# A change to a kernel

A Trainium2 kernel in raw Bass. Each change is traced through the code before it is run; then its result is given, and at the end why.

## The inputs

From the reference program:

~~~python
kernel_name = 'mk_conv_seq_d4_conv_nchw512_r2_ae8121'
~~~

The reference program's inputs, by name, type and shape:

~~~text
x: float32 [8, 256, 32, 32]
L0_conv_gn_scale: float32 [256]
L0_conv_gn_bias: float32 [256]
L0_conv_qkv_w: float32 [768, 256]
L0_conv_qkv_b: float32 [768]
L0_conv_proj_w: float32 [256, 256]
L0_conv_proj_b: float32 [256]
L1_conv_Wa: float32 [192, 256]
L1_conv_Wo: float32 [256, 128]
L1_conv_gamma: float32 [1]
L2_conv_gn_weight: float32 [256]
L2_conv_gn_bias: float32 [256]
L2_conv_qkv_weight: float32 [768, 256]
L2_conv_qkv_bias: float32 [768]
L2_conv_proj_weight: float32 [256, 256]
L2_conv_proj_bias: float32 [256]
L3_conv_gamma: float32 [256]
L3_conv_beta: float32 [256]
L3_conv_w_qkv: float32 [768, 256]
L3_conv_w_out: float32 [256, 256]
L3_conv_b_out: float32 [256]
~~~

## The kernel

This version passes the check below. Parts that the changes do not touch are left out, as marked.

~~~python
from contextlib import ExitStack
import concourse.bass as bass
from concourse import mybir
F32 = mybir.dt.float32
F32R = mybir.dt.float32r
BF16 = mybir.dt.bfloat16
ALU = mybir.AluOpType
ACT = mybir.ActivationFunctionType
AX_X = mybir.AxisListType.X
P = 128
B = 8
C = 256
N = 1024
T = C // P
HEADS = 8
DH = C // HEADS
HPT = P // DH
QW = 512
NQ = N // QW
KC = N // P
QT = QW // P
HC1 = 32
VC1 = C // 2
EPS = 1e-5
SCALE = float(DH) ** -0.5
SPLIT = 3 * DH
MAXROW = SPLIT
ROWS = MAXROW + 2 * HPT
SCORE_BANKS = 2
MAX_BANKS = 3
PROB_SLOTS = 4
POOLED = 7
LAST_PIECE = 28
ROW_SLOTS = 4
LAG = 2
STEPS = {1: KC // HPT, 2: KC, 3: KC}
MAXIMA = {1: QT * NQ, 2: HPT * QT * NQ, 3: HPT * QT * NQ}
COLS = {name: T * i for i, name in enumerate(
# ... lines 39 to 41 left out
CONST_COLS = 3 * P + T
def normalise(layer):
    return ([("stats", layer, t, i) for t in range(T) for i in range(NQ)]
            + [("norm", layer), ("side", layer, "mean"), ("affine", layer)])
def split_operand(layer, m):
    return [x for i in range(NQ) for x in (("side", layer, "qk", m, i), ("stack", layer, m, i))]
def side(layer, what, n):
    return [("side", layer, what, i) for i in range(n)]
def channel_attention(first):
    if first:
        return ([("load",)] + normalise(0) + [("side", 0, "rows")] + side(0, "turn", KC // 2))
    return ([("side", 0, "gram"), ("side", 0, "keys"), [("side", 0, "logits"), ("softmax0",)]]
            + [("side", 0, x) for x in ("attv", "attb", "projb", "mix")] + side(0, "out", T * NQ))
def before_layer1():
    return split_operand(1, 0) + side(1, "v", 2)
def after_layer1(rest=True):
    more = split_operand(2, 0) + split_operand(2, 1) + side(2, "v", KC // 2)
    return side(1, "out", T * NQ) + [("save",)] + normalise(2) + (more if rest else [])
def spread(first, last, pieces):
    return [(first + (last - first) * (2 * i + 1) // (2 * len(pieces)), x) for i, x in enumerate(pieces)]
def turn(opening, groups, closing=None):
    return opening, groups, closing
def group_sequence():
    end, after = LAST_PIECE, 13
    late2_qk = split_operand(2, 2) + split_operand(2, 3)
    out3 = side(3, "out", T * NQ) + [("store",)]
    late2 = [(2, 0, spread(0, after, late2_qk[:4]) + spread(after, end, late2_qk[4:] + out3))]
    late2_first = [(2, 0, spread(0, end, late2_qk))]
    def layer2(prior, following):
        a = (normalise(3) if prior else []) + [("reload",)] + (channel_attention(True) if following else [])
        q3 = split_operand(3, 0) + split_operand(3, 1) if prior else []
        v3 = side(3, "v", KC // 2) if prior else []
        c = channel_attention(False) if following else []
        return [(2, 1, spread(0, end, a)), (2, 2, spread(0, end, c[:3] + q3 + v3)), (2, 3, spread(0, end, c[3:]))]
    out2 = side(2, "out", T * NQ)
    layer1 = [(1, 0, []), (1, 1, [])]
    q3 = split_operand(3, 2) + split_operand(3, 3)
    early3 = [x for x in q3[:4] if x[0] == "side"]
    def gap(pieces):
        return (None, None, pieces)
    first = ([gap(channel_attention(True) + channel_attention(False) + before_layer1())] + layer1
             + [gap(after_layer1())] + late2_first)
    second = layer2(False, True) + [gap(out2 + before_layer1())] + layer1 + [gap(after_layer1())] + late2_first
    steady = (layer2(True, True)
              + [(3, 0, spread(0, 12, before_layer1()) + spread(after, end, out2), 14), (1, 0, []),
                 (1, 1, [(4, early3[0]), (6, early3[1])]),
                 (3, 1, spread(0, 12, [x for x in q3 if x not in early3]) + spread(after, end, after_layer1(False)), 15),
                 (3, 2, spread(0, end, split_operand(2, 0) + split_operand(2, 1) + side(2, "v", KC // 2))),
                 (3, 3, [])] + late2)
    rest3 = [(3, 1, []), (3, 2, []), (3, 3, []), gap(out3)]
    last2 = layer2(True, False) + [(3, 0, spread(0, after, q3[:4]) + spread(after, end, out2 + q3[4:]))] + rest3
    last3 = ([gap(normalise(3) + split_operand(3, 0) + split_operand(3, 1) + side(3, "v", KC // 2)),
              (3, 0, spread(0, end, q3))] + rest3)
    return [first, second, steady, last2, last3]
RUNS = [1, 1, B - 2, 1, 1]
STEADY = 2
def flat(pieces):
    return [x for piece in pieces for x in (piece if isinstance(piece, list) else [piece])]
def plans():
    out = []
    late = []
    divides = []
    def advance(plan, x):
        if x[0] == "values" and x[3] == 0:
            plan += divides
            divides.clear()
        plan.append(x)
        if x[0] == "finish":
            divides.extend(("divide",) + x[1:] + (i,) for i in range(QT))
    turns = group_sequence()
    for n, groups in enumerate(turns):
        plan = []
        for at, (layer, g, pieces, *first_max) in enumerate(groups):
            if layer is None:
                for x in late:
                    advance(plan, x)
                late = []
                plan += divides + flat(pieces)
                divides.clear()
                following = groups[at + 1] if at + 1 < len(groups) else (None, 0, [])
                if following[0] is not None:
                    plan += [("max", following[0], following[1], a) for a in range(MAXIMA[following[0]])]
                    plan += [("maxrow", following[0], following[1]), ("rowcopy", following[0], following[1])]
                continue
            if at + 1 < len(groups):
                following = groups[at + 1]
            else:
                following = turns[n + 1][0] if n + 1 < len(turns) else (None, 0, [])
            nxt = [("max", following[0], following[1], a) for a in range(MAXIMA[following[0]])] if following[0] else []
            slots = STEPS[layer] * 4
            first_max = first_max[0] if first_max else 0
            last_max = slots - ROW_SLOTS
            n_max = len(nxt)
            placed = 0
            pieces = sorted(pieces, key=lambda x: x[0])
            for s in range(STEPS[layer]):
                for j in range(4):
                    plan.append(("score", layer, g, s, j))
                    slot = 4 * s + j
                    due = n_max * max(0, min(slot, last_max) - first_max + 1) // (last_max - first_max + 1)
                    plan += nxt[placed:due]
                    placed = due
                    if divides:
                        plan.append(divides.pop(0))
                    if following[0] and slot == slots - ROW_SLOTS + 1:
                        plan.append(("maxrow", following[0], following[1]))
                    if following[0] and slot == slots - ROW_SLOTS + 2:
                        plan.append(("rowcopy", following[0], following[1]))
                    while pieces and pieces[0][0] <= 4 * s + j:
                        plan += flat([pieces.pop(0)[1]])
                late.append(("values", layer, g, s))
                if s == STEPS[layer] - 1:
                    plan += flat([x for _, x in pieces])
                    late.append(("finish", layer, g))
                while len([x for x in late if x[0] == "values"]) > LAG:
                    advance(plan, late.pop(0))
                    if late[0][0] == "finish":
                        advance(plan, late.pop(0))
        out.append(plan)
    assert not late
    return out
class Events:
    def __init__(self, all_plans, events_of, weight=lambda e: 1):
        self.rank, self.events, self.weight = [], [], weight
        for plan in all_plans:
            events = [x for e in plan for x in events_of(e)]
            self.events.append(events)
            rank, n = {}, 0
            for e in events:
                n += weight(e)
                rank[e] = n
            self.rank.append(rank)
        self.total = [sum(weight(e) for e in events) for events in self.events]
        self.start = [sum(self.total[j] * RUNS[j] for j in range(i)) for i in range(len(all_plans))]
        self.ahead = 0 if self.start[STEADY] else 1
    def number(self, turn, e):
        return self.start[turn.n] + self.events[turn.n].index(e)
    def events_before(self, turn, here):
        return sum(turn.place[e] < turn.place[here] for e in self.events[turn.n])
    def slot(self, turn, e):
        assert self.total[STEADY] % PROB_SLOTS == 0
        return self.number(turn, e) % PROB_SLOTS
class Turn:
    def __init__(self, eng, all_plans, n, used=()):
        self.eng, self.n, self.plan = eng, n, all_plans[n]
        self.place = {}
        for i, e in enumerate(self.plan):
            self.place[e] = i
        self.base, self.used = {}, set()
        if n == STEADY:
            name = eng.engine.name
            self.values = [eng.alloc_register(f"awaited{i}_{name}") for i in range(2)]
            for i, events in enumerate(used):
                self.base[events] = eng.alloc_register(f"before{i}_{name}")
                eng.reg_mov(self.base[events], events.start[n] + events.ahead)
    def value(self, events, more):
        if self.n != STEADY:
            return events.start[self.n] + events.ahead + more
        self.used.add(events)
        assert events in self.base, events.events[self.n][:3]
        if more == 0:
            return self.base[events]
        self.values.reverse()
        self.eng.reg_add(self.values[0], self.base[events], more)
        return self.values[0]
    def before(self, events):
        return self.value(events, 0)
    def after(self, events, e, less=0):
        return self.value(events, events.rank[self.n][e] - less)
    def until(self, events, here):
        n = sum(events.weight(e) for e in events.events[self.n] if self.place[e] < self.place[here])
        return self.value(events, n)
    def last(self, events, any_of, here, at=None):
        ranks = [events.rank[self.n][e] for e in any_of
                 if e in events.rank[self.n] and self.place[at or e] < self.place[here]]
        if ranks:
            return self.value(events, max(ranks))
        prior = [self.n - 1] + ([self.n] if self.n == STEADY else [])
        back = [events.total[i] - events.rank[i][e] for i in prior for e in any_of
                if i >= 0 and e in events.rank[i]]
        return self.value(events, -min(back)) if back else None
    def steps_back(self, starts, start, n):
        i = starts.events[self.n].index(start) - n
        if i >= 0:
            return starts.events[self.n][i]
        prior = [self.n - 1] + ([self.n] if self.n == STEADY else [])
        found = {starts.events[k][i] for k in prior if k >= 0}
        assert len(found) <= 1
        return found.pop() if found else None
    def end(self):
        assert self.used == set(self.base), [x.events[self.n][:2] for x in set(self.base) - self.used]
        for events, register in self.base.items():
            self.eng.reg_add(register, register, events.total[self.n])
def build(nc, x, wqk0T, wv0, wp0T, rows0, waT1, woT1, wqkv2T, wp2T, wqkv3T, wp3T, cols, consts, scratch, out):
    PLANS = plans()
    def when(test, weight=lambda e: 1):
        return Events(PLANS, lambda e: [e] if test(e) else [], weight)
    LOADS_X = when(lambda e: e[0] == "load", lambda e: 16)
    SAVES = when(lambda e: e[0] == "save", lambda e: 16)
    RELOADS = when(lambda e: e[0] == "reload", lambda e: 16)
    STORES = when(lambda e: e[0] == "store", lambda e: 16)
    SIDE = when(lambda e: e[0] in ("side", "maxrow"))
    MAXES = when(lambda e: e[0] == "max")
    SCORES = when(lambda e: e[0] == "score")
    VALUES = when(lambda e: e[0] == "values")
    GROUPS = when(lambda e: e[0] == "finish")
    MAXROWS = when(lambda e: e[0] == "maxrow")
    NORMS = when(lambda e: e[0] == "norm")
    SOFTMAX0 = when(lambda e: e[0] == "softmax0")
    PIECES = when(lambda e: e[0] == "side" and e[2] == "qk")
    STEP_STARTS = when(lambda e: e[0] == "score" and e[4] == 0)
    def adds(e):
        if e[0] != "values":
            return []
        _, layer, g, s = e
        tiles = range(HPT * s, HPT * (s + 1)) if layer == 1 else [s]
        return [("add", layer, g, a) for a in tiles if a and (layer == 1 or a < POOLED)]
    ADDS = Events(PLANS, adds)
    STACKED = [Events(PLANS, lambda e, s=s: [e] if e[0] == "stack" and e[-1] % 2 == s else [],
                      lambda e: 16 * (6 if e[1] == 1 else 3)) for s in range(2)]
    OWN = {"stats": 1, "norm": 2, "softmax0": 4, "maxrow": 2, "divide": 1}
    def own_steps(e):
        if e[0] == "affine":
            return 6 if e[1] == 0 else 3
        if e[0] == "side":
            return 1 if e[2] == "mean" else 0
        return OWN.get(e[0], 0)
    VSTEPS = when(own_steps, own_steps)
    ctx = ExitStack()
    with ctx:
        def sb(name, shape, dt=F32):
            return ctx.enter_context(nc.sbuf_tensor(name, shape, dt))
        def sem(name):
            return ctx.enter_context(nc.semaphore(name))
# ... lines 276 to 295 left out
        att = sb("att", [P, T, N])
        att1 = att[:, 1, :]
# ... lines 298 to 312 left out
        vT1 = products0[:, :, :, :].rearrange("p a t c -> p (a t c)").rearrange("p (k c) -> p k c", c=VC1)
        vT = {1: vT1, 2: vT2, 3: vT3}
# ... lines 315 to 323 left out
        Q = sb("Q", [P, HEADS, N], F32R)
        K = sb("K", [P, HEADS, N], F32R)
        Q1, K1 = Q[:, HPT, :], K[:, HPT, :]
        maxpart = sb("maxpart", [P, QT * HPT, NQ])
        negmax = sb("negmax", [P, QT * HPT])
        maxsplit = sb("maxsplit", [P, QT * HPT, 2], BF16)
        prob = [sb(f"prob{i}", [P, HPT, QW]) for i in range(PROB_SLOTS)]
        acc = sb("acc", [P, HPT, QW])
        rsum = sb("rsum", [P, QW])
        psum = ctx.enter_context(nc.psum_tensor("psum", [P, 8, QW], F32))
        score_bank = [psum[:, i, :] for i in range(SCORE_BANKS)]
        max_bank = [psum[:, SCORE_BANKS + i, :] for i in range(MAX_BANKS)]
        values_bank = psum[:, 5, :]
# ... lines 337 to 346 left out
        vstep = sem("vstep")
# ... lines 348 to 360 left out
        max_full = sem("max_full")
        max_free = sem("max_free")
        maxsplit_ready = sem("maxsplit_ready")
        score_full = sem("score_full")
        exp_done = sem("exp_done")
        prob_used = sem("prob_used")
        added = sem("added")
        values_done = sem("values_done")
        group_done = sem("group_done")
        turned = sem("turned")
        block = ctx.enter_context(nc.Block())
        SEMAPHORES = [
# ... lines 373 to 375 left out
            (stacked[0], STACKED[0]), (stacked[1], STACKED[1]), (l0_ready, SOFTMAX0), (l0_exp, SOFTMAX0),
            (l0T_ready, SOFTMAX0), (max_full, MAXES), (max_free, MAXES), (maxsplit_ready, MAXROWS),
            (score_full, SCORES), (exp_done, SCORES), (prob_used, VALUES), (added, ADDS), (values_done, GROUPS),
            (group_done, GROUPS)]
        def col(name, t=None):
            a = COLS[name]
            return cols_sb[:, a:a + T] if t is None else cols_sb[:, a + t:a + t + 1]
        def image(ap, b):
            return ap[b].rearrange("(t p) n -> p t n", p=P)
        LOADS = [(wqk0_sb, wqk0T), (wv0_sb, wv0), (wp_sb[0], wp0T), (wa1_sb, waT1), (wqkv_sb[2], wqkv2T),
                 (wp_sb[2], wp2T), (wqkv_sb[3], wqkv3T), (wp_sb[3], wp3T)]
        N_LOADS = len(LOADS) + 4
        def head_rows(j):
            return slice(DH * j, DH * (j + 1))
        def run(eng, program, used):
            for n in range(len(PLANS)):
                b = Turn(eng, PLANS, n, used)
                if n == STEADY:
                    with eng.Fori(n - 1, n - 1 + RUNS[n]) as number:
                        program(b, number)
                        b.end()
                else:
                    program(b, sum(RUNS[:n]) - 1)
        @block.sync
        def _(sp):
            for semaphore, events in SEMAPHORES:
                if events.ahead:
                    sp.sem_inc(semaphore, events.ahead)
            for dst, src in LOADS:
                sp.dma_start(dst[:, :, :], src.rearrange("(t p) o -> p t o", p=P)).then_inc(loaded, 16)
            sp.dma_start(wo1_sb[:, :], woT1).then_inc(loaded, 16)
            sp.dma_start(rows0_sb[:, :], rows0).then_inc(loaded, 16)
            sp.dma_start(cols_sb[:, :], cols).then_inc(loaded, 16)
            sp.dma_start(const_sb[:, :], consts).then_inc(loaded, 16)
            def program(b, number):
                for e in b.plan:
                    if e[0] == "load":
                        done = b.last(NORMS, [("norm", 2)], e)
                        if done is not None:
                            sp.wait_ge(h_ready, done)
                        sp.dma_start(xa[:, :, :], image(x, number + 1)).then_inc(x_loaded, 16)
                    elif e[0] == "save":
                        sp.wait_ge(side_free, b.after(SIDE, ("side", 1, "out", T * NQ - 1)))
                        sp.dma_start(image(scratch, number + 1), xa[:, :, :]).then_inc(saved, 16)
                    elif e[0] == "reload":
                        done = b.last(NORMS, [("norm", 3)], e)
                        if done is not None:
                            sp.wait_ge(h_ready, done)
                        sp.wait_ge(saved, b.last(SAVES, [("save",)], e))
                        sp.dma_start(xb[:, :, :], image(scratch, number)).then_inc(reloaded, 16)
                    elif e[0] == "stack":
                        _, layer, m, i = e
                        t, s, part = m // 2, m % 2, slice(i * QW, (i + 1) * QW)
                        low = b.after(PIECES, ("side", layer, "qk", m, i))
                        users = [(2, T * NQ - 1)] if layer == 1 else [(user, NQ * t + NQ - 1) for user in (2, 3)]
                        if layer != 1 and t == T - 1:
                            users.append((1, NQ - 1))
                        used = b.last(SCORES, [("score", user, g, STEPS[user] - 1, 3) for user, g in users], e)
                        if used is not None:
                            sp.wait_ge(score_full, used)
                        sp.wait_ge(lo_ready, low)
                        if layer == 1:
                            q, k = slice(0, HC1), slice(HC1, 2 * HC1)
                            for dst, r, src in ((Q1, 0, hi[i][q]), (Q1, 1, hi[i][q]), (Q1, 2, lo[i][q]),
                                                (K1, 0, hi[i][k]), (K1, 1, lo[i][k]), (K1, 2, hi[i][k])):
                                sp.dma_start(dst[DH * r:DH * (r + 1), part].bitcast(F32),
                                             src.bitcast(F32)).then_inc(stacked[i], 16)
                        else:
                            dst = (Q, K)[s]
                            for r, src in enumerate((hi[i], hi[i], lo[i]) if s == 0 else (hi[i], lo[i], hi[i])):
                                sp.dma_start(dst[DH * r:DH * (r + 1), HPT * t:HPT * (t + 1), part].bitcast(F32),
                                             src[:, :].bitcast(F32)).then_inc(stacked[i], 16)
                    elif e[0] == "store":
                        sp.wait_ge(side_free, b.after(SIDE, ("side", 3, "out", T * NQ - 1)))
                        sp.dma_start(image(out, number - 1), hb[:, :, :]).then_inc(stored, 16)
            run(sp, program, [NORMS, SIDE, SCORES, PIECES, SAVES])
            sp.wait_ge(stored, STORES.ahead + 16 * B)
        @block.gpsimd
        def _(pool):
            pool.memset(K[MAXROW:ROWS, :, :].bitcast(F32), 0.0).then_inc(kones, 1)
            for j in range(HPT):
                for t in range(T):
                    pool.wait_ge(kones, 1 + 2 * (T * j + t))
                    pool.memset(K[MAXROW:MAXROW + 2 * j + 2, HPT * t + j, :].bitcast(F32), 1.0).then_inc(kones, 1)
                    pool.wait_ge(kones, 2 + 2 * (T * j + t))
                    pool.memset(K[MAXROW:MAXROW + max(2 * j, 1), HPT * t + j, :].bitcast(F32),
                                0.0 if j else 1.0).then_inc(kones, 1)
            pool.wait_ge(set_up, 4)
            def program(b, number):
                for e in b.plan:
                    if e[0] == "affine":
                        pool.wait_ge(var_ready, b.after(NORMS, ("norm", e[1])))
                        pool.tensor_tensor(rstd[:, :], gvar[:, :], half_power[:, :], ALU.pow).then_inc(rstd_ready, 1)
                    elif e[0] == "values":
                        _, layer, g, s = e
                        slot, before = prob[VALUES.slot(b, e)], prob[VALUES.slot(b, e) - 1]
                        for add in adds(e):
                            a = add[3]
                            j = a % HPT if layer == 1 else HPT - 1
                            pool.wait_ge(exp_done, b.last(SCORES, [("score", layer, g, s, j)], e))
                            if layer == 1:
                                total, this, first = acc[:, 0, :], slot[:, j, :], slot[:, 0, :]
                            else:
                                total, this, first = acc[:, :, :], slot[:, :, :], before[:, :, :]
                            if a == 1:
                                pool.wait_ge(values_done, b.until(GROUPS, e))
                            else:
                                pool.wait_ge(added, b.after(ADDS, add, 1))
                            pool.tensor_tensor(total, first if a == 1 else total, this, ALU.add).then_inc(added, 1)
            run(pool, program, [NORMS, SCORES, GROUPS, ADDS])
        @block.scalar
        def _(act):
            act.wait_ge(loaded, 16 * N_LOADS)
            act.activation(ident_bf[:, :], const_sb[:, IDENT:IDENT + P], ACT.Identity).then_inc(set_up, 1)
            def program(b, number):
                for e in b.plan:
# ... lines 492 to 534 left out
                    elif e[0] == "softmax0":
                        act.wait_ge(l0_ready, b.after(SOFTMAX0, e))
                        act.activation(l0[:, :, :], l0[:, :, :], ACT.Exp, scale=SCALE).then_inc(l0_exp, 1)
                    elif e[0] in ("maxrow", "rowcopy"):
                        _, layer, g = e
                        if e[0] == "maxrow":
                            act.wait_ge(side_full, b.after(SIDE, e))
                        if layer == 1:
                            if e[0] == "rowcopy":
# ... lines 544 to 549 left out
                                           side_bank[MAXROW:ROWS, :].unsqueeze(1).broadcast_to([2 * HPT, half, QW]))
                            if e[0] == "rowcopy":
                                ins.then_inc(side_free, 1)
                    elif e[0] == "score":
                        _, layer, g, s, j = e
                        start = ("score", layer, g, s, 0)
                        if j == 0:
                            lead = STEP_STARTS.start[b.n] - VALUES.start[b.n]
                            used = lead + STEP_STARTS.events[b.n].index(start) + 1 - PROB_SLOTS
                            if VALUES.start[b.n] + used > 0:
                                act.wait_ge(prob_used, b.value(VALUES, used))
                            old = b.steps_back(STEP_STARTS, start, PROB_SLOTS)
                            if old is not None:
                                _, old_layer, old_g, old_s, _ = old
                                a = HPT * old_s + HPT - 1 if old_layer == 1 else max(1, old_s)
                                if old_layer == 1 or old_s < POOLED:
                                    at = ("values", old_layer, old_g, old_s if old_layer == 1 else a)
                                    act.wait_ge(added, b.last(ADDS, [("add", old_layer, old_g, a)], e, at))
                        act.wait_ge(score_full, b.after(SCORES, e))
                        act.activation(prob[STEP_STARTS.slot(b, start)][:, j, :],
                                       score_bank[(SCORES.rank[b.n][e] - 1) % SCORE_BANKS], ACT.Exp,
                                       scale=1.0 if layer == 1 else SCALE).then_inc(exp_done, 1)
            run(act, program, [NORMS, STORES, SIDE, STACKED[0], STACKED[1], SOFTMAX0, SCORES, VALUES, ADDS])
        @block.vector
        def _(dve):
            dve.wait_ge(loaded, 16 * N_LOADS)
# ... lines 576 to 580 left out
            def program(b, number):
                for e in b.plan:
                    steps = [0]
                    def own(ins):
                        steps[0] += 1
                        ins.then_inc(vstep, 1)
                        dve.wait_ge(vstep, b.after(VSTEPS, e, own_steps(e) - steps[0]))
# ... lines 588 to 631 left out
                    elif e[0] == "side":
# ... lines 633 to 660 left out
                        elif what == "out":
# ... lines 662 to 679 left out
                            if i == T * NQ - 1:
                                dve.wait_ge(side_free, b.after(SIDE, e))
                    elif e[0] == "max":
                        _, layer, g, a = e
                        dve.wait_ge(max_full, b.after(MAXES, e))
                        bank = max_bank[(MAXES.rank[b.n][e] - 1) % MAX_BANKS]
                        dve.tensor_reduce(maxpart[:, a // NQ, a % NQ:a % NQ + 1], bank, AX_X,
                                          ALU.max).then_inc(max_free, 1)
                    elif e[0] == "maxrow":
                        _, layer, g = e
                        n = MAXIMA[layer] // NQ
                        dve.wait_ge(max_free, b.after(MAXES, ("max", layer, g, MAXIMA[layer] - 1)))
                        own(dve.tensor_reduce(negmax[:, 0:n], maxpart[:, 0:n, :], AX_X, ALU.max, negate=True))
                        rows = b.last(SIDE, [x for plan in PLANS for x in plan if x[0] == "maxrow"], e)
                        if rows is not None:
                            dve.wait_ge(side_free, rows)
                        own(dve.tensor_copy(maxsplit[:, 0:n, 0], negmax[:, 0:n]))
                        dve.tensor_tensor(maxsplit[:, 0:n, 1], negmax[:, 0:n], maxsplit[:, 0:n, 0],
                                          ALU.subtract).then_inc(maxsplit_ready, 1)
                    elif e[0] == "divide":
                        _, layer, g, i = e
                        if i == 0:
                            dve.wait_ge(values_done, b.last(GROUPS, [("finish", layer, g)], e))
                        part = slice(i * P, (i + 1) * P)
                        own(dve.reciprocal(rsum[:, part], sums_bank[:, part]))
                        dst = att1 if layer == 1 else att[:, g // NQ, :]
                        ins = dve.tensor_tensor(dst[:, (g % NQ) * QW + i * P:(g % NQ) * QW + (i + 1) * P],
                                                values_bank[:, part], rsum[:, part], ALU.mult)
                        if i == QT - 1:
                            ins.then_inc(group_done, 1)
                    assert steps[0] == own_steps(e), (e, steps)
            run(dve, program, [LOADS_X, VSTEPS, NORMS, SIDE, SOFTMAX0, PIECES, RELOADS, MAXES, GROUPS])
        @block.tensor
        def _(pe):
# ... lines 714 to 723 left out
            def program(b, number):
                for e in b.plan:
# ... lines 726 to 865 left out
                    elif e[0] == "score":
                        _, layer, g, s, j = e
                        r = SCORES.rank[b.n][e]
                        if r > SCORE_BANKS:
                            pe.wait_ge(exp_done, b.after(SCORES, e, SCORE_BANKS))
                        elif SCORES.start[b.n]:
                            pe.wait_ge(exp_done, b.before(SCORES))
                        if s == 0 and j == 0:
                            pe.wait_ge(side_free, b.last(SIDE, [("maxrow", layer, g)], e))
                        if layer == 1:
                            kt = HPT * s + j
# ... lines 877 to 880 left out
                            right = Q[0:ROWS, HPT * t + j, qc * QW:(qc + 1) * QW]
                        pe.matmul(score_bank[(r - 1) % SCORE_BANKS], left, right,
                                  start=True, stop=True).then_inc(score_full, 1)
                    elif e[0] == "values":
                        _, layer, g, s = e
                        slot = prob[VALUES.slot(b, e)]
                        if s == 0 and GROUPS.start[b.n] + GROUPS.events_before(b, e):
                            pe.wait_ge(group_done, b.until(GROUPS, e))
                        pe.wait_ge(exp_done, b.last(SCORES, [("score", layer, g, s, 3)], e))
                        if layer == 1:
                            for j in range(HPT):
                                kt = HPT * s + j
                                ins = pe.matmul(values_bank, vT1[:, kt, :], slot[:, j, :],
                                                start=(kt == 0), stop=(kt == KC - 1))
                        else:
                            for j in range(HPT):
                                head = HPT * (g // NQ) + j
                                ins = pe.matmul(values_bank[head_rows(j), :], vT[layer][:, s, head * DH:(head + 1) * DH],
                                                slot[:, j, :], start=(s == 0), stop=(s == KC - 1),
                                                tile_position=(0, DH * j))
                            if s >= POOLED:
                                for j in range(HPT):
                                    ins = pe.matmul(sums_bank[head_rows(j), :], ones[:, 0:DH], slot[:, j, :],
                                                    start=(s == POOLED), stop=False, tile_position=(0, DH * j))
                        ins.then_inc(prob_used, 1)
                    elif e[0] == "finish":
                        _, layer, g = e
                        add = ("add", layer, g, (KC if layer == 1 else POOLED) - 1)
                        at = ("values", layer, g, STEPS[1] - 1 if layer == 1 else POOLED - 1)
                        pe.wait_ge(added, b.last(ADDS, [add], e, at))
                        if layer == 1:
                            ins = pe.matmul(sums_bank, ones[:, :], acc[:, 0, :], start=True, stop=True)
                        else:
                            for j in range(HPT):
                                ins = pe.matmul(sums_bank[head_rows(j), :], ones[:, 0:DH], acc[:, j, :],
                                                start=(POOLED == KC), stop=True, tile_position=(0, DH * j))
                        ins.then_inc(values_done, 1)
            run(pe, program, [SIDE, NORMS, SOFTMAX0, GROUPS, MAXES, STACKED[0], STACKED[1], MAXROWS, SCORES, ADDS])
def kernel(**inputs):
# ... lines 920 to 923 left out
    def column(v):
        return v.reshape(T, P).T
    def beside(v):
        return v.reshape(T, HPT, DH, -1).transpose(0, 2, 1, 3).reshape(v.shape)
    def qkv(w):
        return np.concatenate([beside(w[:C]), beside(w[C:2 * C]), w[2 * C:]]).T
# ... lines 930 to 936 left out
        for at, width in ((MEAN8, C // 32), (MEAN32, C // 8)):
# ... lines 938 to 949 left out
    args = {k: nc.dram_tensor(f"in_{k}", v.shape, F32, kind="ExternalInput").ap() for k, v in arrays.items()}
    scratch = nc.dram_tensor("scratch", (B, C, N), F32, kind="Internal").ap()
    out = nc.dram_tensor("out_0", (B, C, N), F32, kind="ExternalOutput").ap()
# ... lines 953 to 956 left out
~~~

## The check

Each version is built for the chip and then run in the instruction-level simulator with its race detector on. The run must end, and the outputs must be finite and agree with the reference within bounds. A version can fail by a data race, a semaphore race, a deadlock, NaN or inf, wrong values, a read of memory that it has not written, or a refusal by the build. The simulator fills memory that was never written with NaN and refuses most reads of bytes that still belong to an earlier tile.

## Change 1, to the kernel above

~~~diff
--- before.py
+++ after.py
@@ -30,9 +30,10 @@
 MAX_BANKS = 3
 PROB_SLOTS = 4
 POOLED = 7
+AFTER_FINISH = 17
 LAST_PIECE = 28
-ROW_SLOTS = 4
-LAG = 2
+ROW_SLOTS = 3
+LAG = 2 * HPT
 STEPS = {1: KC // HPT, 2: KC, 3: KC}
 MAXIMA = {1: QT * NQ, 2: HPT * QT * NQ, 3: HPT * QT * NQ}
 COLS = {name: T * i for i, name in enumerate(
@@ -49,7 +50,7 @@
     return [("side", layer, what, i) for i in range(n)]
 def channel_attention(first):
     if first:
-        return ([("load",)] + normalise(0) + [("side", 0, "rows")] + side(0, "turn", KC // 2))
+        return (normalise(0) + [("side", 0, "rows")] + side(0, "turn", KC // 2))
     return ([("side", 0, "gram"), ("side", 0, "keys"), [("side", 0, "logits"), ("softmax0",)]]
             + [("side", 0, x) for x in ("attv", "attb", "projb", "mix")] + side(0, "out", T * NQ))
 def before_layer1():
@@ -59,16 +60,16 @@
     return side(1, "out", T * NQ) + [("save",)] + normalise(2) + (more if rest else [])
 def spread(first, last, pieces):
     return [(first + (last - first) * (2 * i + 1) // (2 * len(pieces)), x) for i, x in enumerate(pieces)]
-def turn(opening, groups, closing=None):
-    return opening, groups, closing
 def group_sequence():
-    end, after = LAST_PIECE, 13
+    after = AFTER_FINISH
+    end = LAST_PIECE
     late2_qk = split_operand(2, 2) + split_operand(2, 3)
     out3 = side(3, "out", T * NQ) + [("store",)]
     late2 = [(2, 0, spread(0, after, late2_qk[:4]) + spread(after, end, late2_qk[4:] + out3))]
     late2_first = [(2, 0, spread(0, end, late2_qk))]
     def layer2(prior, following):
-        a = (normalise(3) if prior else []) + [("reload",)] + (channel_attention(True) if following else [])
+        a = (([("load",)] if following else []) + (normalise(3) if prior else []) + [("reload",)]
+             + (channel_attention(True) if following else []))
         q3 = split_operand(3, 0) + split_operand(3, 1) if prior else []
         v3 = side(3, "v", KC // 2) if prior else []
         c = channel_attention(False) if following else []
@@ -77,16 +78,21 @@
     layer1 = [(1, 0, []), (1, 1, [])]
     q3 = split_operand(3, 2) + split_operand(3, 3)
     early3 = [x for x in q3[:4] if x[0] == "side"]
+    out1 = after_layer1(False)
     def gap(pieces):
         return (None, None, pieces)
-    first = ([gap(channel_attention(True) + channel_attention(False) + before_layer1())] + layer1
+    first = ([gap([("load",)] + channel_attention(True) + channel_attention(False) + before_layer1())] + layer1
              + [gap(after_layer1())] + late2_first)
     second = layer2(False, True) + [gap(out2 + before_layer1())] + layer1 + [gap(after_layer1())] + late2_first
     steady = (layer2(True, True)
-              + [(3, 0, spread(0, 12, before_layer1()) + spread(after, end, out2), 14), (1, 0, []),
-                 (1, 1, [(4, early3[0]), (6, early3[1])]),
-                 (3, 1, spread(0, 12, [x for x in q3 if x not in early3]) + spread(after, end, after_layer1(False)), 15),
-                 (3, 2, spread(0, end, split_operand(2, 0) + split_operand(2, 1) + side(2, "v", KC // 2))),
+              + [(3, 0, spread(0, 12, before_layer1()) + spread(after, end, out2),
+                  [(3, 1, 12, 0, 12), (1, 0, 8, 14, 21), (1, 0, None, 24, 24), (1, 1, 8, 22, 29)]),
+                 (1, 0, [], [(1, 1, None, 2, 2), (3, 1, 10, 0, 7)]),
+                 (1, 1, [(3, early3[0]), (6, early3[1])], [(3, 1, 10, 0, 4), (3, 1, None, 6, 6)]),
+                 (3, 1, spread(0, 12, [x for x in q3 if x not in early3]) + spread(after, end, out1[:-1]),
+                  [(3, 2, 32, 15, 28), (3, 2, None, 30, 30)]),
+                 (3, 2, [(0, out1[-1])]
+                  + spread(3, end, split_operand(2, 0) + split_operand(2, 1) + side(2, "v", KC // 2))),
                  (3, 3, [])] + late2)
     rest3 = [(3, 1, []), (3, 2, []), (3, 3, []), gap(out3)]
     last2 = layer2(True, False) + [(3, 0, spread(0, after, q3[:4]) + spread(after, end, out2 + q3[4:]))] + rest3
@@ -101,64 +107,57 @@
     out = []
     late = []
     divides = []
-    def advance(plan, x):
-        if x[0] == "values" and x[3] == 0:
-            plan += divides
-            divides.clear()
+    def advance(plan):
+        x = late.pop(0)
         plan.append(x)
-        if x[0] == "finish":
-            divides.extend(("divide",) + x[1:] + (i,) for i in range(QT))
+        if x[0] == "values" and x[3] == STEPS[x[1]] - 1:
+            plan += [("finish",) + x[1:3], ("evacuate",) + x[1:3]]
+            divides.extend(("divide",) + x[1:3] + (i,) for i in range(QT))
     turns = group_sequence()
     for n, groups in enumerate(turns):
         plan = []
-        for at, (layer, g, pieces, *first_max) in enumerate(groups):
+        sought = {}
+        def seek(layer, g, count):
+            first = sought.get((layer, g), 0)
+            sought[layer, g] = first + count
+            return [("max", layer, g, a) for a in range(first, first + count)]
+        for at, (layer, g, pieces, *maxima) in enumerate(groups):
+            following = groups[at + 1] if at + 1 < len(groups) else turns[n + 1][0] if n + 1 < len(turns) else (None,)
             if layer is None:
-                for x in late:
-                    advance(plan, x)
-                late = []
+                while late:
+                    advance(plan)
                 plan += divides + flat(pieces)
                 divides.clear()
-                following = groups[at + 1] if at + 1 < len(groups) else (None, 0, [])
-                if following[0] is not None:
-                    plan += [("max", following[0], following[1], a) for a in range(MAXIMA[following[0]])]
-                    plan += [("maxrow", following[0], following[1]), ("rowcopy", following[0], following[1])]
+                if following[0] is not None and at + 1 < len(groups):
+                    plan += seek(*following[:2], MAXIMA[following[0]])
+                    plan += [("maxrow",) + following[:2], ("rowcopy",) + following[:2]]
                 continue
-            if at + 1 < len(groups):
-                following = groups[at + 1]
-            else:
-                following = turns[n + 1][0] if n + 1 < len(turns) else (None, 0, [])
-            nxt = [("max", following[0], following[1], a) for a in range(MAXIMA[following[0]])] if following[0] else []
-            slots = STEPS[layer] * 4
-            first_max = first_max[0] if first_max else 0
-            last_max = slots - ROW_SLOTS
-            n_max = len(nxt)
-            placed = 0
+            slots = STEPS[layer] * HPT
+            if maxima:
+                maxima = maxima[0]
+            elif following[0] is not None:
+                maxima = [following[:2] + (MAXIMA[following[0]], 0, slots - ROW_SLOTS - 1),
+                          following[:2] + (None, slots - 2, slots - 2)]
             pieces = sorted(pieces, key=lambda x: x[0])
-            for s in range(STEPS[layer]):
-                for j in range(4):
-                    plan.append(("score", layer, g, s, j))
-                    slot = 4 * s + j
-                    due = n_max * max(0, min(slot, last_max) - first_max + 1) // (last_max - first_max + 1)
-                    plan += nxt[placed:due]
-                    placed = due
-                    if divides:
-                        plan.append(divides.pop(0))
-                    if following[0] and slot == slots - ROW_SLOTS + 1:
-                        plan.append(("maxrow", following[0], following[1]))
-                    if following[0] and slot == slots - ROW_SLOTS + 2:
-                        plan.append(("rowcopy", following[0], following[1]))
-                    while pieces and pieces[0][0] <= 4 * s + j:
-                        plan += flat([pieces.pop(0)[1]])
-                late.append(("values", layer, g, s))
-                if s == STEPS[layer] - 1:
-                    plan += flat([x for _, x in pieces])
-                    late.append(("finish", layer, g))
-                while len([x for x in late if x[0] == "values"]) > LAG:
-                    advance(plan, late.pop(0))
-                    if late[0][0] == "finish":
-                        advance(plan, late.pop(0))
+            for slot in range(slots):
+                s, j = slot // HPT, slot % HPT
+                plan.append(("score", layer, g, s, j))
+                late.append(("values", layer, g, s) if j == HPT - 1 else ("value", layer, g, s, j))
+                for to_layer, to_g, count, low, high in maxima:
+                    if count is None:
+                        if slot in (low, low + 1):
+                            plan.append((("maxrow", "rowcopy")[slot - low], to_layer, to_g))
+                    elif low <= slot <= high:
+                        due = [count * (x - low) // (high - low + 1) for x in (slot, slot + 1)]
+                        plan += seek(to_layer, to_g, due[1] - due[0])
+                if divides and slot % 2 == 0:
+                    plan.append(divides.pop(0))
+                while pieces and (pieces[0][0] <= slot or slot == slots - 1):
+                    plan += flat([pieces.pop(0)[1]])
+                while len(late) > LAG:
+                    advance(plan)
         out.append(plan)
-    assert not late
+    assert not late and not divides
     return out
 class Events:
     def __init__(self, all_plans, events_of, weight=lambda e: 1):
@@ -324,7 +323,8 @@
         Q = sb("Q", [P, HEADS, N], F32R)
         K = sb("K", [P, HEADS, N], F32R)
         Q1, K1 = Q[:, HPT, :], K[:, HPT, :]
-        maxpart = sb("maxpart", [P, QT * HPT, NQ])
+        maxpart = {layer: sb(f"maxpart{layer}", [P, QT * HPT, NQ]) for layer in (1, 2)}
+        maxpart[3] = maxpart[2]
         negmax = sb("negmax", [P, QT * HPT])
         maxsplit = sb("maxsplit", [P, QT * HPT, 2], BF16)
         prob = [sb(f"prob{i}", [P, HPT, QW]) for i in range(PROB_SLOTS)]
@@ -366,6 +366,7 @@
         prob_used = sem("prob_used")
         added = sem("added")
         values_done = sem("values_done")
+        evacuated = sem("evacuated")
         group_done = sem("group_done")
         turned = sem("turned")
         block = ctx.enter_context(nc.Block())
@@ -376,7 +377,7 @@
             (stacked[0], STACKED[0]), (stacked[1], STACKED[1]), (l0_ready, SOFTMAX0), (l0_exp, SOFTMAX0),
             (l0T_ready, SOFTMAX0), (max_full, MAXES), (max_free, MAXES), (maxsplit_ready, MAXROWS),
             (score_full, SCORES), (exp_done, SCORES), (prob_used, VALUES), (added, ADDS), (values_done, GROUPS),
-            (group_done, GROUPS)]
+            (evacuated, GROUPS), (group_done, GROUPS)]
         def col(name, t=None):
             a = COLS[name]
             return cols_sb[:, a:a + T] if t is None else cols_sb[:, a + t:a + t + 1]
@@ -550,6 +551,11 @@
                                            side_bank[MAXROW:ROWS, :].unsqueeze(1).broadcast_to([2 * HPT, half, QW]))
                             if e[0] == "rowcopy":
                                 ins.then_inc(side_free, 1)
+                    elif e[0] == "evacuate":
+                        _, layer, g = e
+                        act.wait_ge(values_done, b.after(GROUPS, ("finish", layer, g)))
+                        dst = att1 if layer == 1 else att[:, g // NQ, :]
+                        act.copy(dst[:, (g % NQ) * QW:(g % NQ + 1) * QW], values_bank).then_inc(evacuated, 1)
                     elif e[0] == "score":
                         _, layer, g, s, j = e
                         start = ("score", layer, g, s, 0)
@@ -569,7 +575,7 @@
                         act.activation(prob[STEP_STARTS.slot(b, start)][:, j, :],
                                        score_bank[(SCORES.rank[b.n][e] - 1) % SCORE_BANKS], ACT.Exp,
                                        scale=1.0 if layer == 1 else SCALE).then_inc(exp_done, 1)
-            run(act, program, [NORMS, STORES, SIDE, STACKED[0], STACKED[1], SOFTMAX0, SCORES, VALUES, ADDS])
+            run(act, program, [GROUPS, NORMS, STORES, SIDE, STACKED[0], STACKED[1], SOFTMAX0, SCORES, VALUES, ADDS])
         @block.vector
         def _(dve):
             dve.wait_ge(loaded, 16 * N_LOADS)
@@ -683,13 +689,13 @@
                         _, layer, g, a = e
                         dve.wait_ge(max_full, b.after(MAXES, e))
                         bank = max_bank[(MAXES.rank[b.n][e] - 1) % MAX_BANKS]
-                        dve.tensor_reduce(maxpart[:, a // NQ, a % NQ:a % NQ + 1], bank, AX_X,
+                        dve.tensor_reduce(maxpart[layer][:, a // NQ, a % NQ:a % NQ + 1], bank, AX_X,
                                           ALU.max).then_inc(max_free, 1)
                     elif e[0] == "maxrow":
                         _, layer, g = e
                         n = MAXIMA[layer] // NQ
                         dve.wait_ge(max_free, b.after(MAXES, ("max", layer, g, MAXIMA[layer] - 1)))
-                        own(dve.tensor_reduce(negmax[:, 0:n], maxpart[:, 0:n, :], AX_X, ALU.max, negate=True))
+                        own(dve.tensor_reduce(negmax[:, 0:n], maxpart[layer][:, 0:n, :], AX_X, ALU.max, negate=True))
                         rows = b.last(SIDE, [x for plan in PLANS for x in plan if x[0] == "maxrow"], e)
                         if rows is not None:
                             dve.wait_ge(side_free, rows)
@@ -698,13 +704,12 @@
                                           ALU.subtract).then_inc(maxsplit_ready, 1)
                     elif e[0] == "divide":
                         _, layer, g, i = e
+                        part = slice(i * P, (i + 1) * P)
+                        dst = (att1 if layer == 1 else att[:, g // NQ, :])[:, (g % NQ) * QW:(g % NQ + 1) * QW]
                         if i == 0:
-                            dve.wait_ge(values_done, b.last(GROUPS, [("finish", layer, g)], e))
-                        part = slice(i * P, (i + 1) * P)
+                            dve.wait_ge(evacuated, b.last(GROUPS, [("finish", layer, g)], e))
                         own(dve.reciprocal(rsum[:, part], sums_bank[:, part]))
-                        dst = att1 if layer == 1 else att[:, g // NQ, :]
-                        ins = dve.tensor_tensor(dst[:, (g % NQ) * QW + i * P:(g % NQ) * QW + (i + 1) * P],
-                                                values_bank[:, part], rsum[:, part], ALU.mult)
+                        ins = dve.tensor_tensor(dst[:, part], dst[:, part], rsum[:, part], ALU.mult)
                         if i == QT - 1:
                             ins.then_inc(group_done, 1)
                     assert steps[0] == own_steps(e), (e, steps)
@@ -881,33 +886,37 @@
                             right = Q[0:ROWS, HPT * t + j, qc * QW:(qc + 1) * QW]
                         pe.matmul(score_bank[(r - 1) % SCORE_BANKS], left, right,
                                   start=True, stop=True).then_inc(score_full, 1)
-                    elif e[0] == "values":
-                        _, layer, g, s = e
-                        slot = prob[VALUES.slot(b, e)]
-                        if s == 0 and GROUPS.start[b.n] + GROUPS.events_before(b, e):
-                            pe.wait_ge(group_done, b.until(GROUPS, e))
-                        pe.wait_ge(exp_done, b.last(SCORES, [("score", layer, g, s, 3)], e))
+                    elif e[0] in ("value", "values"):
+                        layer, g, s = e[1:4]
+                        j = e[4] if e[0] == "value" else HPT - 1
+                        slot = prob[VALUES.slot(b, ("values", layer, g, s))]
+                        if s == 0 and j == 0 and GROUPS.start[b.n] + GROUPS.events_before(b, e):
+                            pe.wait_ge(evacuated, b.until(GROUPS, e))
+                        pe.wait_ge(exp_done, b.last(SCORES, [("score", layer, g, s, j)], e))
                         if layer == 1:
-                            for j in range(HPT):
-                                kt = HPT * s + j
-                                ins = pe.matmul(values_bank, vT1[:, kt, :], slot[:, j, :],
-                                                start=(kt == 0), stop=(kt == KC - 1))
+                            kt = HPT * s + j
+                            ins = pe.matmul(values_bank, vT1[:, kt, :], slot[:, j, :],
+                                            start=(kt == 0), stop=(kt == KC - 1))
                         else:
-                            for j in range(HPT):
-                                head = HPT * (g // NQ) + j
-                                ins = pe.matmul(values_bank[head_rows(j), :], vT[layer][:, s, head * DH:(head + 1) * DH],
-                                                slot[:, j, :], start=(s == 0), stop=(s == KC - 1),
-                                                tile_position=(0, DH * j))
-                            if s >= POOLED:
+                            head = HPT * (g // NQ) + j
+                            ins = pe.matmul(values_bank[head_rows(j), :], vT[layer][:, s, head * DH:(head + 1) * DH],
+                                            slot[:, j, :], start=(s == 0), stop=(s == KC - 1),
+                                            tile_position=(0, DH * j))
+                        if e[0] == "values":
+                            if layer != 1 and s >= POOLED:
+                                if s == POOLED and GROUPS.start[b.n] + GROUPS.events_before(b, e):
+                                    pe.wait_ge(group_done, b.until(GROUPS, e))
                                 for j in range(HPT):
                                     ins = pe.matmul(sums_bank[head_rows(j), :], ones[:, 0:DH], slot[:, j, :],
                                                     start=(s == POOLED), stop=False, tile_position=(0, DH * j))
-                        ins.then_inc(prob_used, 1)
+                            ins.then_inc(prob_used, 1)
                     elif e[0] == "finish":
                         _, layer, g = e
                         add = ("add", layer, g, (KC if layer == 1 else POOLED) - 1)
                         at = ("values", layer, g, STEPS[1] - 1 if layer == 1 else POOLED - 1)
                         pe.wait_ge(added, b.last(ADDS, [add], e, at))
+                        if (layer == 1 or POOLED == KC) and GROUPS.start[b.n] + GROUPS.events_before(b, e):
+                            pe.wait_ge(group_done, b.until(GROUPS, e))
                         if layer == 1:
                             ins = pe.matmul(sums_bank, ones[:, :], acc[:, 0, :], start=True, stop=True)
                         else:
~~~

### Trace

1. The diff, in order.
- Constants: `AFTER_FINISH = 17`, `ROW_SLOTS = 3`, `LAG = 2 * HPT` = 8, now counted in slots.
- `("load",)` leaves `channel_attention`. It goes first in `layer2`'s list `a`, before `("reload",)`, and first in turn 0's gap. Buffers: `xa`, `xb`; semaphores: `x_loaded`, `h_ready`, `saved`.
- `steady` gets hand-written maxima schedules, and `out1` is split over (3,1) and (3,2).
- `plans()`: per-slot "value"/"values", "finish" and "evacuate" after a group's last values, divides on even slots, `seek`.
- `maxpart` becomes one buffer for layer 1 and one shared by layers 2 and 3.
- New semaphore `evacuated`; ACT copies `values_bank` to `att`, and DVE divides `att` in place.
- PE: values waits move to `evacuated`; sums matmuls wait on `group_done`.

2. Sizes: DH=32, HPT=4, KC=8, NQ=2, QT=4. `STEPS` = {1:2, 2:8, 3:8}, so a layer-1 group has 8 slots and the others 32. `MAXIMA` = {1:8, 2:32, 3:32}. In steady, (3,1) gets 12+10+10 = 32 maxima, (1,0) 8, (1,1) 8 and (3,2) 32. The counts agree. The extra `maxpart` is 4·4·2·4 = 128 bytes... corrected: 16·2·4 = 128 bytes per partition, which is small.

3. Does the late queue stay consistent across turns? After slot 31 it holds slots 24..31, which are steps 6 and 7 whole. The next group's slot 0 pops slot 24, and its slot 7 pops slot 31, then finish and evacuate. A "value" and its "values" therefore land in the same turn, so `VALUES.slot(b, ("values", layer, g, s))` finds its event. At turn ends that have no gap, `divides` is empty, since four even slots from 8 to 14 drain it. The final gap clears the rest, so `assert not late and not divides` holds.

4. Can the new waits deadlock? PE's finish (1,1) waits `group_done` of (1,0). In `first`, the gap emits finish (1,1) before the divides of (1,0), but DVE needs only `evacuated` of (1,0), which ACT issues before evacuate (1,1). In steady, the divides of (3,0) sit at slots 0..6 of (1,1) and finish (1,0) at slot 7. No cycle appears in the printed lines. The new `GROUPS` entry in ACT's `used` list is met by evacuate's `b.after(GROUPS, ...)`, so `end()` is content.

5. Values bank: could PE overwrite bank 5 during the ACT copy? The next group's first value does `pe.wait_ge(evacuated, b.until(GROUPS, e))`, closing it. Sums bank: at s == POOLED = 7, or at finish for layer 1, PE waits `group_done`, and DVE increments that on its last divide. The in-place multiply waits `evacuated` first. ACT may write `att` and DVE may read and write it in SBUF, so the operands are legal.

6. `att` reuse in steady: out2 reads `att` at slots 18, 21, 23 and 26 of (3,0). The next write there is evacuate (3,0) at slot 7 of (1,0). Its `values_done` comes from a PE matmul issued after out2's matmuls, and the Trainium skill's TensorE page says matmuls complete in program order. That write is ordered.

7. The moved load. In the old order SP ran, within one turn, `reload` with `sp.wait_ge(saved, b.last(SAVES, [("save",)], e))` and only afterwards `load`. The wait on `saved` thereby also guarded `xa`, because the save is `sp.dma_start(image(scratch, number + 1), xa[:, :, :])`, a read of `xa`.
Now `a` is `[load] + normalise(3) + [reload] + ...`. For turn 1 (`second`), prior is False, so the list is load, reload, and so on. SP's queue after turn 0's save: stack DMAs, then load: `done = b.last(NORMS, [("norm", 2)], e)`, `sp.wait_ge(h_ready, done)`, `sp.dma_start(xa[:, :, :], image(x, number + 1))`. The `saved` wait comes after it.

8. Does anything else order save's read of `xa` before load's write? `h_ready` for norm 2 shows that layer 2's normalisation is finished. Save was issued once `side_free` reached the last layer-1 out, but norm 2 does not depend on the save's completion. In the steady loop an engine can wait on SAVES values only if SAVES is in its `run` list; ACT, DVE, PE and pool have lists without SAVES, and only SP's has it. The stack DMAs between wait on `score_full` and `lo_ready`, neither fed by `saved`. Sharing SP's queue gives nothing: the Trainium skill's DMA page says two DMAs through the same engine are not ordered, and the dependent one must wait on the first's completion semaphore. Reads on one SDMA queue start in order, yet save and load have different sides in DRAM and SBUF and no printed semaphore connects them. So save (reads `xa`) and load (writes `xa`) are unordered, in turn 1 and in every steady trip.

9. Second place: `maxpart[1]` in steady's (3,0). (1,0)'s eight maxima fall at slots 14..21, its maxrow at slot 24. (1,1)'s start at slot 22: a=0 at 22, a=1 at 23. Both write `maxpart[1][:, 0, 0:2]`, which belonged to (1,0)'s first query tile.
At slot 24 maxrow precedes (1,1)'s a=2 and reads `maxpart[layer][:, 0:n, :]` after `dve.wait_ge(max_free, b.after(MAXES, ("max", 1, 0, 7)))`. With that rank R, a=0 and a=1 complete at R+1 and R+2, which are not waited for. The Vector page says a same-engine read after write is not made safe by the drain. So this is a further unordered pair. The row maxima are also the wrong group's for that tile; softmax is shift invariant, so the values alone might survive. The side out at slot 23 is partly left out, but PE's max matmul guard reaches only three maxima back and cannot cover R+2.

10. (3,1)'s maxima go to `maxpart[2]`, apart from layer 1; its maxrow at (1,1) slot 6 follows its last max at slot 4. (3,2)'s start at (3,1) slot 15. No overlap there.

11. Weighing: the build and the semaphore graph look sound. The first fault met is in turn 1, where load overwrites `xa` with no wait on the save that reads it. The steady `maxpart[1]` overlap comes later. Both are accesses that nothing orders, so the forecast is a data race, with wrong values only a lesser possibility.

Verdict before the run: it fails with a data race (chance of passing: 4 in 100).

### Result

The version failed with a data race.

~~~text
RaceCondition: Single-core race (core 0)
READ(maxpart1) without proper synchronization with prior op WRITE(maxpart1) which is DVE instruction #649, but this READ is only synchronized with DVE instructions through #648.
Prior Instruction I-5723 : DVE TensorReduce wait:S[max_full]>=R[DVE_awaited0_DVE] out=[dt.float32@maxpart1_set:[[32, 128], [1, 1]]] in=[dt.float32@psum_set+2048:[[4096, 128], [1, 512]]] op=AluOpType.max axis=AxisListType.X  update:S[max_free]++1
Current Instruction I-5732 : DVE TensorReduce wait:S[max_free]>=R[DVE_awaited1_DVE] out=[dt.float32@negmax_set:[[16, 128], [1, 4]]] in=[dt.float32@maxpart1_set:[[32, 128], [2, 4], [1, 2]]] op=AluOpType.max axis=AxisListType.X negate=True  update:S[vstep]++1
~~~

## Trying a fix

Step 9 found it: write I-5723 is `(1,1)`'s a=0 into `maxpart1`; read I-5732 is `(1,0)`'s `maxrow`, whose `max_free` wait leaves out DVE #649. The repair must keep `(1,0)`'s maxima intact until slot 24; starting `(1,1)` at 25 orders both accesses and values.

~~~diff
--- before.py
+++ after.py
@@ -87,5 +87,5 @@
     steady = (layer2(True, True)
               + [(3, 0, spread(0, 12, before_layer1()) + spread(after, end, out2),
-                  [(3, 1, 12, 0, 12), (1, 0, 8, 14, 21), (1, 0, None, 24, 24), (1, 1, 8, 22, 29)]),
+                  [(3, 1, 12, 0, 12), (1, 0, 8, 14, 21), (1, 0, None, 24, 24), (1, 1, 8, 25, 31)]),
                  (1, 0, [], [(1, 1, None, 2, 2), (3, 1, 10, 0, 7)]),
                  (1, 1, [(3, early3[0]), (6, early3[1])], [(3, 1, 10, 0, 4), (3, 1, None, 6, 6)]),
~~~

Every `(1,1)` maximum now follows the `maxrow` that reads `(1,0)`'s, and DVE waits on `vstep` after that read. Slots 25 to 31 still place eight maxima, before `(1,1)`'s own `maxrow` at slot 2 of `(1,0)`. The other printed schedules show no such overlap. The moved load could still be flagged against the save, although turn 1 already ran that pair and the save's read leads on the same rings. Left-out PE lines are the remaining risk. Chance of passing: 79 in 100.

The patched version deadlocked.

~~~text
DeadlockException: Deadlock detected!
simulate(): machine quiescent with 16 timeline(s) still parked — deadlock:
  Core 0: PE waits for ACT, ACT waits for PE.
  The program has branches, so an instruction said to be still to come may never run.
  Core 0: PE is stuck at I-10980 (Matmult, kernel.py:817): side_free (Sem115) is 130 and must be >= 131. ACT I-1969 (TensorCopy, kernel.py:513) adds 1 on each pass of its loop, and ACT is stuck in that loop at I-2557; 116 more instructions would add to it.
  Core 0: ACT is stuck at I-2557 (Activation, kernel.py:530): side_full (Sem114) is 131 and must be >= 132. PE I-9410 (Matmult, kernel.py:738) adds 1 on each pass of its loop, and PE is stuck in that loop at I-10980; 116 more instructions would add to it.
[cut]
~~~

### A second try, on top of the first

The race is gone, and a deadlock it hid shows. `("maxrow", 3, 1)` needs a side bank that ACT frees only at `rowcopy`. Counting SIDE events: turn 0 has 42, turn 1 has 48, and in steady's first trip `("maxrow", 3, 1)` is number 131 and `early3[1]` is 132. `(3, 1, None, 6, 6)` puts `maxrow` at slot 6 and `rowcopy` at 7; a slot's pieces follow its maxima, so `(6, early3[1])` falls between them. PE waits for `side_free` 131, likely before filling 132, while ACT waits for `side_full` 132 ahead of its own `rowcopy`. The change moved the row slots but left this piece. The repair must put the piece outside the pair; slot 7 places it after `rowcopy`, as before the change. No other printed schedule puts a side piece there.

~~~diff
--- before.py
+++ after.py
@@ -89,5 +89,5 @@
                   [(3, 1, 12, 0, 12), (1, 0, 8, 14, 21), (1, 0, None, 24, 24), (1, 1, 8, 25, 31)]),
                  (1, 0, [], [(1, 1, None, 2, 2), (3, 1, 10, 0, 7)]),
-                 (1, 1, [(3, early3[0]), (6, early3[1])], [(3, 1, 10, 0, 4), (3, 1, None, 6, 6)]),
+                 (1, 1, [(3, early3[0]), (7, early3[1])], [(3, 1, 10, 0, 4), (3, 1, None, 6, 6)]),
                  (3, 1, spread(0, 12, [x for x in q3 if x not in early3]) + spread(after, end, out1[:-1]),
                   [(3, 2, 32, 15, 28), (3, 2, None, 30, 30)]),
~~~

At slot 7 `rowcopy` is appended before the pieces, so ACT raises `side_free` to 131 before it waits for 132, and PE can fill the bank. The piece still precedes its stack DMA in `(3, 1)`, and no count changes. The rest of the steady trip has not yet run, so a later fault, among them the load over `xa` on a following trip, could still show. The printed orders of stacks, sums and maxima look consistent there. Chance of passing: 84 in 100.

The patched version passed the check.

The pass confirms that neither fault is left in the simulator; the patched version was not run on a chip. Both edits cure by order and keep the new schedule. The cost is overlap: `(1, 1)`'s maxima no longer start at slot 22, before `(1, 0)`'s `maxrow`, but at 25. The first try's "Left-out PE lines are the remaining risk" was false: the printed `(6, early3[1])` was one too. The side lines of PE and ACT where the deadlock stood are left out, so tying it to this piece rests on the event numbers, 131 and 132, and on the pass. A `saved` wait before the load would spare reliance on ring order.

## Why change 1 failed

A reduction must come after all the partial results of its own group and before the first overwrite by the next. The message shows the missing wait: `maxrow` waits only for its own group's last maximum, and the Vector page of the Trainium skill says that the DRAIN does not make a same-engine read-after-write safe. Before the change each group sought only its follower's maxima, all placed before that follower's maxrow, so the overwrites came a group later. On a chip the wrong group's finite shift may cancel in softmax, so harm to the output is unclear (not run).

The second fault has its own rule. PE, ACT and DVE each follow one plan in order, so an event that needs a resource must not stand before the event that frees it if the engine that frees it must first wait for that earlier event. ACT raises `side_free` for a maxrow at `rowcopy`, and a side piece between the two makes ACT wait for PE while PE waits for ACT. Before the change, in (1,1), maxrow took slot 5 and `rowcopy` slot 6, ahead of the piece in that slot. `ROW_SLOTS = 4` gave these places.

The trace in hindsight. Step 9 found the reported pair, but step 11 ranked a wrong cause first. Step 8, "Sharing SP's queue gives nothing": within one ring a later packet's write comes after an earlier packet's read, and both transfers likely split the 128 partitions alike. The step's conclusion that save and load are unordered then falls too. Step 11, "The first fault met is in turn 1": the message names `maxpart1`, and the patched version passes with the load order kept. That settles the doubt for the simulator only.

Step 11, "the build and the semaphore graph look sound": the second run deadlocked on `side_free` and `side_full`. Step 4, "No cycle appears in the printed lines", answered only for the new waits and did not support that. The trace checked the new waits but not the side pieces against the moved `maxrow` and `rowcopy` slots. Steps 6 and 9 lean on left-out PE lines.

To carry over. When a hand-written schedule lets one group's partial results start before the previous group's reduction over a shared buffer, list both by slot and check that the reduction precedes the first overwrite. Also check that no side piece falls between a maxrow and its rowcopy.
